# A change to a kernel

A Trainium2 kernel in raw Bass. Each change is traced through the code before it is run; then its result is given, and at the end why.

## The inputs

From the reference program:

~~~python
kernel_name = 'mk_flamingo_gated_d2_seqx_r8_ba0e2f'
~~~

The reference program's inputs, by name, type and shape:

~~~text
x: float32 [8, 56, 128]
ctx_1024: float32 [8, 1500, 128]
g_xattn: float32 [2]
g_ffn: float32 [2]
L0_ffn_w_q: float32 [128, 1024]
L0_ffn_keys: float32 [8, 32, 2, 64]
L0_ffn_w_down: float32 [8192, 128]
L0_ffn_w_up: float32 [8192, 128]
L1_xattn_Wq: float32 [128, 128]
L1_xattn_bq: float32 [128]
L1_xattn_Wk: float32 [128, 128]
L1_xattn_bk: float32 [128]
L1_xattn_Wv: float32 [128, 128]
L1_xattn_bv: float32 [128]
L1_xattn_Wo: float32 [128, 128]
L1_xattn_bo: float32 [128]
L1_ffn_W_router: float32 [128, 8]
L1_ffn_b_router: float32 [8]
L1_ffn_W1: float32 [8, 128, 512]
L1_ffn_b1: float32 [8, 512]
L1_ffn_W2: float32 [8, 512, 128]
L1_ffn_b2: float32 [8, 128]
~~~

## The kernel

This version passes the check below. Parts that the changes do not touch are left out, as marked.

~~~python
from contextlib import ExitStack
import concourse.bass as bass
from concourse import mybir
ALU = mybir.AluOpType
ACT = mybir.ActivationFunctionType
AX_X = mybir.AxisListType.X
F32 = mybir.dt.float32
BF16 = mybir.dt.bfloat16
F16 = mybir.dt.float16
I32 = mybir.dt.int32
U32 = mybir.dt.uint32
P = 128
BIG = 1.0e20
# ... lines 14 to 23 stand in the diff
    NS = NI // C
    assert NS * C == NI and NS < LB and D == P
    BS = LB * (NJ + NS - 2)
    assert NI <= 2048
    STEPS = NJ + NS - 1
    PADJ = NS - 1
    JW = NJ + PADJ
    SLOT = C + 1
    OFF = float(NS * SLOT + 1)
    NEVER = 4096.0
    assert 2 * LB * SLOT - OFF <= 2048
# ... lines 35 to 49 stand in the diff
    DH = D // NH
    HQ = NH * NJ
    NCH = -(-NI // P)
    VT, VTW = NH // 2, 2 * DH + 1
    VW = VT * VTW
    UNITS = NH // 2 * NPIECE
    PRODUCTS = ((0, 0), (1, 0), (2, 0), (0, 2), (0, 1), (1, 1))
    NPR = len(PRODUCTS) * 2 * DH
    KPIECE = 375
# ... lines 59 to 66 stand in the diff
    NE, F = W1.shape[0], W1.shape[2]
    FC = F // P
    TT = TOK // 4
    CUT = 3 * TT
    LN_COLS = ((0, TOK),) + 3 * ((0, CUT), (CUT, TOK))
    LN_BANK = (0, 0, 7, 0, 3, 0, 3)
    TILES = (range(3), range(3, 4))
    assert CUT % NJ == 0
    with ExitStack() as ctx:
        def sb(name, shape, dt=F32):
            return ctx.enter_context(nc.sbuf_tensor(name, shape, dt))
        def sem(name):
            return ctx.enter_context(nc.semaphore(name))
        banks = ctx.enter_context(nc.psum_tensor("banks", [P, 8, 512], F32))
        ps = [banks[:, i, :] for i in range(8)]
        ctxT = sb("ctxT", [P, NB * NI])
        N_DIST, N_NAT, N_JUMP, N_R = NB * BS + P, RING * NS * D, NJ * C, (STEPS + 1) * SLOT
        arena = sb("arena", [P, N_DIST + N_NAT + N_JUMP + N_R])
        o_nat, o_jump, o_R = N_DIST, N_DIST + N_NAT, N_DIST + N_NAT + N_JUMP
        dist = arena[0:C, 0:N_DIST]
        nat = arena[0:C, o_nat:o_jump].rearrange("c (r s d) -> c r s d", r=RING, s=NS)
        jump = arena[:, o_jump:o_R]
# ... lines 89 to 104 left out
        assert o_nv + N_B // 2 <= 10 * N_B
        gate = work[:, 10 * N_B:]
        taken = 0
        def later(rows, n, dt=F32):
            nonlocal taken
            words = n if dt == F32 else -(-n // 2)
            ap = work[0:rows, taken:taken + words]
            taken += words
# ... lines 113 to 123 stand in the diff
        G = 2 * DH
        meanw = sb("meanw", [P, P])
        ones = sb("ones", [P, P])
        blk = sb("blk", [P, P])
# ... lines 128 to 131 left out
        twice = sb("twice", [P, SLOT * 2])
        one16 = sb("one16", [P, P], F16)
        never16 = sb("never16", [P, P], F16)
        minusb = sb("minusb", [P, P], BF16)
        rowc2 = sb("rowc2", [C, NS])
        rowc21 = sb("rowc21", [C, NS])
        acc = sb("acc", [P, STEPS], F16)
        blk16 = sb("blk16", [P, P], F16)
# ... lines 140 to 142 left out
        hit_at = mring[:, NB * ZW:NB * ZW + 2 * SLOT]
        EB = work[0:C, 6 * N_B:6 * N_B + NB * ZW].rearrange("c (b j) -> c b j", b=NB)
        assert NB * ZW + 2 * SLOT <= 2 * N_B and NB * ZW <= 2 * N_B
        Pm = R[0:C, 0:2 * NS * 2 * NJ].rearrange("c (r s n) -> c r s n", r=2, s=NS)
        U = work[:, 8 * N_B:8 * N_B + NB // 2 * D].rearrange("p (t d) -> p t d", d=D)
        o_am = 8 * N_B + NB // 2 * D
# ... lines 149 to 152 left out
        x_tok = sb("x_tok", [TT, 4, D])
        xT = sb("xT", [P, TOK])
        xc = sb("xc", [P, TOK])
# ... lines 156 to 162 stand in the diff
        o_fold = N_R - 3 * FOLD
        wq_sb = R[:, o_fold:o_fold + FOLD]
        keyn = R[0:2 * NK, o_fold + FOLD:o_fold + 2 * FOLD].rearrange("k (c f) -> k c f", f=P)
# ... lines 166 to 168 left out
        kiota = later(TT, 2 * NHK * NK)
        mxs = sb("mxs", [TT, 4, 2 * NHK])
        ixs = sb("ixs", [TT, 4, 2 * NHK])
        score = sb("score", [TT, 4, NHK])
        idxf = sb("idxf", [TT, 4, NHK])
        idx = sb("idx", [TT, 4 * NHK], U32)
        hcol = sb("hcol", [TT, 4, NHK])
        gath = arena[0:TT, 0:4 * NHK * 2 * D].rearrange("p (t h d) -> p t h d", t=4, h=NHK)
# ... lines 177 to 216 left out
        W2s = arena[:, NE * F:2 * NE * F].rearrange("p (u d) -> p u d", d=D)
        assert 2 * NE * F <= N_DIST
        Wr = sb("Wr", [P, NE])
        brB = sb("brB", [TT, NE])
        b1s = sb("b1s", [P, NE * F // P])
        b2s = sb("b2s", [P, NE])
        eiota = sb("eiota", [TT, 4, NE])
        lg = later(TT, 6 * 4 * NE).rearrange("p (i n) -> p i n", i=6)
        rs = sb("rs", [TT, 8, 4])
        wparts = sb("wparts", [TT, 4, 3 * NE], BF16)
        wT = later(3 * NE, TOK, BF16)
        sele = prod[0:3 * NE, :].bitcast(BF16)[:, 0:NE * P].rearrange("p (e n) -> p e n", n=P)
        hT = arena[:, o_nat:o_nat + 4 * TOK].rearrange("p (r n) -> p r n", r=4)
# ... lines 230 to 244 stand in the diff
        s_std = sem("deviation_ready")
        s_xn = sem("normalized_ready")
# ... lines 247 to 258 stand in the diff
        s_dt = sem("distances_by_lane")
        s_dtc = sem("distances_by_lane_copied")
# ... lines 261 to 283 left out
        s_kd = [sem(f"key_parts_stored{r}") for r in range(KRING)]
# ... lines 285 to 343 left out
        s_hc = sem("hidden_copied")
        s_yu = sem("hidden_used")
# ... lines 346 to 371 stand in the diff
                sp.dma_start(key_parts[n // KPB, :, :, i:i + KPIECE].rearrange("x p i -> p x i"),
# ... lines 373 to 384 stand in the diff
            for a in range(2):
                for p in range(2):
                    sp.dma_start(keyn[NK * a:NK * (a + 1), 4 * p:4 * p + 4, 64 * a:64 * a + 64], kv[a, p]
                                 ).then_inc(s_keys, 16)
            sp.wait_ge(s_wz, 1)
            for dst, src in ((Wq_sb, Wq), (Wv_sb, Wv)):
                sp.dma_start(dst, src[:, :]).then_inc(s_w, 16)
            r = G
            for g in range(VT):
                q, half = 32 * (g % 4), g // 4
                sp.dma_start(WoAB[q:q + r, half, :], Wo[G * g:G * g + r, :]).then_inc(s_w, 16)
                sp.dma_start(bvAB[q:q + r, half:half + 1], bv[G * g:G * g + r].rearrange("(d a) -> d a", a=1)
                             ).then_inc(s_w, 16)
            sp.dma_start(Wr[:, :], W_router[:, :]).then_inc(s_w, 16)
            sp.dma_start(brB[:, :], bass.AP(tensor=b_router.tensor, offset=0, ap=[[0, TT], [1, NE]])
                         ).then_inc(s_w, 16)
            sp.dma_start(b2s[:, :], b2.rearrange("e d -> d e"), allow_slow_non_contiguous=True).then_inc(s_w, 16)
# ... lines 402 to 408 left out
            for r in range(KRING):
                sp.wait_ge(s_kd[r], 16 * len(range(r, NKP, KRING)))
            sp.wait_ge(s_vc, NCH // 4 * NB)
            for t in range(4):
                sp.wait_ge(s_gath[t], 16 * NHK)
            for b in range(2):
                load_key_parts(b)
            sp.wait_ge(s_otok, 4)
            load_key_parts(2)
            for b in range(3, NB):
                sp.wait_ge(s_s2, NCH * (b - 2))
                load_key_parts(b)
            sp.wait_ge(s_s2, NCH * (NB - NB % 3))
            sp.dma_start(W1s, W1.rearrange("e d f -> d e f")).then_inc(s_w12, 16)
            sp.dma_start(W2s, W2.rearrange("e (c p) d -> p (e c) d", p=P)).then_inc(s_w12, 16)
            sp.wait_ge(s_fc, 1)
            sp.dma_start(out.rearrange("b j d -> (b j) d").rearrange("(t p) d -> p t d", t=4),
                         x_tok[:, :, :]).then_inc(s_out, 16)
            sp.wait_ge(s_out, 16)
        @block.gpsimd
        def _(pool):
            n = 0
            def done(ins):
                nonlocal n
                n += 1
                ins.then_inc(s_pool, 1)
# ... lines 435 to 438 left out
            done(nc.gpsimd.iota(twice[:, :], [[1, 2 * SLOT]], base=-int(OFF), channel_multiplier=0,
                                allow_small_or_imprecise_dtypes=True))
            done(nc.gpsimd.iota(rowc2[:, :], [[2 * SLOT, NS]], base=2 - int(OFF), channel_multiplier=2,
                                allow_small_or_imprecise_dtypes=True))
            pool.wait_ge(s_pool, n)
            done(nc.gpsimd.affine_select(out=ident[:, :], in_=ident[:, :], compare_op=ALU.not_equal, fill=1.0,
# ... lines 445 to 447 left out
            bv_ = blk[:, :].rearrange("p (b s) -> p b s", s=LB)
            done(nc.gpsimd.affine_select(out=bv_, in_=bv_, compare_op=ALU.is_ge, fill=0.0,
                                         base=0, pattern=[[-LB, NB], [0, LB]], channel_multiplier=1))
            pool.wait_ge(s_pool, n)
# ... lines 452 to 466 stand in the diff
            done2 = lambda ins: ins.then_inc(s_t, 1)
            pool.wait_ge(s_lane32, 1)
# ... lines 469 to 472 left out
            done2(nc.gpsimd.tensor_scalar(mku[:, :], mk2[:, :], -1.0, 1.0, ALU.mult, ALU.add))
            done2(nc.gpsimd.memset(bvAB[:, :], 0.0))
            pool.wait_ge(s_uT, 2)
            for r in range(KRING):
                pool.wait_ge(s_kd[r], 16 * len(range(r, NKP, KRING)))
# ... lines 478 to 505 left out
            nc.gpsimd.memset(ctxT[NPR:P, 0:2 * KPW], 1.0 + 0x3F80 / 2.0 ** 23).then_inc(s_one, 1)
# ... lines 507 to 525 left out
            for b in range(NB - 1):
# ... lines 527 to 532 left out
                step(nc.gpsimd.tensor_tensor(nd[:, :, :].rearrange("p i (a q) -> p (i a) q", a=2),
                                             m4[:, :, 0, :], m4[:, :, 1, :], ALU.add))
                nc.gpsimd.tensor_tensor(half(1), half(1), mku[:, 0:1].broadcast_to([P, 2 * NJ]), ALU.add
                                        ).then_inc(s_ndm, 1)
                pool.wait_ge(s_rcp, b + 1)
                step(nc.gpsimd.tensor_tensor(half(0), half(0), half(1), ALU.mult))
                nc.gpsimd.tensor_tensor(OAB[:, :, b * NJ:(b + 1) * NJ], half(0).rearrange("p (a q) -> p a q", a=2),
                                        bvAB[:, :].unsqueeze(2).broadcast_to([P, 2, NJ]), ALU.add
                                        ).then_inc(s_ob, 1)
        @block.scalar
        def _(act):
            act.dma_start(g4[:, 0:2], bass.AP(tensor=g_xattn.tensor, offset=0, ap=[[0, P], [1, 2]])
                          ).then_inc(s_small, 16)
            act.dma_start(g4[:, 2:4], bass.AP(tensor=g_ffn.tensor, offset=0, ap=[[0, P], [1, 2]])
# ... lines 547 to 585 stand in the diff
                    act.wait_ge(s_scan, DT_STEPS * (q - 1))
                nc.scalar.activation(dts[:, (q % 2) * PIECE:(q % 2 + 1) * PIECE], ps[q % 2][:, 0:PIECE],
                                     ACT.Copy).then_inc(s_dtc, 1)
            def key_step(n):
                if n < NKP:
                    act.wait_ge(s_kp, n + 1)
                    if n >= KRING:
                        act.wait_ge(s_kd[n % KRING], 16 * (n // KRING))
                    nc.scalar.activation(kq[n % KRING][:, 0, :], ps[KBANKS[n % KRING]][:, 0:KPIECE], ACT.Identity,
                                         bias=cols[:, 1:2]).then_inc(s_kx[0], 1)
                for x in (1, 2):
                    m = n - x
                    if 0 <= m < NKP:
                        act.wait_ge(s_kr[x - 1], m + 1)
                        nc.scalar.activation(kq[m % KRING][:, x, :], ps[KBANKS[m % KRING]][:, 0:KPIECE], ACT.Identity,
                                             bias=cols[:, 1:2]).then_inc(s_kx[x], 1)
            def rise_signs(k):
                act.wait_ge(s_rise, k + 1)
# ... lines 604 to 622 stand in the diff
            for n in range(NKP, NKP + 2):
                key_step(n)
            def path_starts(g):
                for s in range(NS):
                    i = g * NS + s
# ... lines 628 to 632 left out
            def path_sums(g):
                act.wait_ge(s_ex, g + 1)
                for par in range(2):
                    nc.scalar.activation(U[64 * par:64 * par + NJ, g, :], ps[SUM_BANK[g]][64 * par:64 * par + NJ, 0:D],
                                         ACT.Copy).then_inc(s_u, 1)
# ... lines 638 to 642 left out
            nc.scalar.activation(keyT[:, :], ps[7], ACT.Copy).then_inc(s_foldc, 1)
# ... lines 644 to 648 left out
            nc.scalar.activation(fold[:, :], ps[1], ACT.Copy).then_inc(s_fold_sb, 1)
            path_sums(2)
            path_sums(3)
            def deviation(k):
                lo, hi = LN_COLS[k]
# ... lines 654 to 656 left out
            for part, tiles in enumerate(TILES):
# ... lines 658 to 660 left out
                nc.scalar.activation(x_tok[:, t0:t1, :], ps[4 + part][0:TT, t0 * D:t1 * D].rearrange(
                    "p (t d) -> p t d", d=D), ACT.Copy).then_inc(s_xnc, 1)
# ... lines 663 to 686 left out
            def maxima_rows(b):
                act.wait_ge(s_nmt, b + 1)
                nc.scalar.activation(QP[NPR:NPR + 3, :, b, :], maxrows[b % 2], ACT.Copy).then_inc(s_nmc, 1)
# ... lines 690 to 742 left out
            nc.scalar.activation(wT, ps[2].bitcast(BF16)[0:3 * NE, 0:TOK], ACT.Copy).then_inc(s_wtc, 1)
            for e in range(NE):
# ... lines 745 to 749 left out
                nc.scalar.activation(wBs[:, e % 2, :], ps[3 + e % 2][:, 0:TOK], ACT.Copy).then_inc(s_wbc, 1)
# ... lines 751 to 754 left out
            nc.scalar.activation(x_tok[:, :, :], ps[1][0:TT, :].rearrange("p (t d) -> p t d", d=D), ACT.Copy
                                 ).then_inc(s_fc, 1)
        @block.vector
        def _(ve):
            n = 0
            def link(ins):
                nonlocal n
                n += 1
                ins.then_inc(s_dve, 1)
# ... lines 764 to 773 stand in the diff
            ve.wait_ge(s_pool, 6)
            link(nc.vector.tensor_scalar(lane_i[:, :], pidx[:, :], LB - 1, None, ALU.bitwise_and))
            nc.vector.tensor_scalar(rowc21[:, :], rowc2[:, :], 1.0, None, ALU.add)
# ... lines 777 to 784 left out
            nc.vector.memset(view(gate[:, :], [[SLOT, TB], [1, 1]]), -2.0 * NEVER)
            link(nc.vector.memset(R[:, 0:SLOT], BIG))
# ... lines 787 to 801 stand in the diff
                link(nc.vector.tensor_tensor(xc[:, lo:hi], xT[:, lo:hi], ps[LN_BANK[k]][:, lo:hi], ALU.subtract))
                nc.vector.tensor_tensor(xsq[:, lo:hi], xc[:, lo:hi], xc[:, lo:hi], ALU.mult).then_inc(s_cen, 1)
            def scale(k):
                lo, hi = LN_COLS[k]
# ... lines 806 to 850 stand in the diff
                    ve.wait_ge(s_uT, part + 1)
                    x4 = xT[:, :].rearrange("p (t a j) -> p t a j", a=2, j=NJ)[:, t0:t1, :, :]
                    nc.vector.scalar_tensor_tensor(
                        out=x4, in0=ps[(3, 6)[part]][:, :].rearrange("p (t a j) -> p t a j", a=2, j=64)[
                            :, t0:t1, :, 0:NJ], scalar=gt[:, 0:1], in1=x4, op0=ALU.mult, op1=ALU.add
                        ).then_inc(s_xr, 1)
                    ve.wait_ge(s_xr, part + 1)
                def choose(t):
                    ve.wait_ge(s_sim, t + 1)
                    sims = ps[t][0:TT, :].rearrange("p (g k) -> p g k", k=NK)
                    eq = prod[0:TT, 0:2 * NHK * NK]
                    eq3 = eq.rearrange("p (g k) -> p g k", k=NK)
                    link(nc.vector.tensor_reduce(mxs[:, t, :], sims, AX_X, ALU.max))
# ... lines 864 to 869 left out
                    nc.vector.tensor_scalar(idx[:, t * NHK:(t + 1) * NHK], idxf[:, t, :], float(NK * NK + NK), None,
                                            ALU.add).then_inc(s_idx, 1)
# ... lines 872 to 890 left out
                def down(t):
# ... lines 892 to 894 left out
                    nc.vector.tensor_reduce(hcol[:, t, :], pr, AX_X, ALU.add).then_inc(s_hcol, 1)
# ... lines 896 to 904 left out
                def add_memory(part):
                    lo, hi = LN_COLS[3 + part]
                    ve.wait_ge(s_oT, part + 1)
                    nc.vector.scalar_tensor_tensor(out=xT[:, lo:hi], in0=ps[(1, 6)[part]][:, lo:hi], scalar=gt[:, 2:3],
                                                   in1=xT[:, lo:hi], op0=ALU.mult, op1=ALU.add).then_inc(s_xr, 1)
# ... lines 910 to 921 left out
            def attention_layer():
# ... lines 923 to 1003 left out
                def add_attention(part):
                    lo, hi = LN_COLS[5 + part]
                    ve.wait_ge(s_wo, part + 1)
                    link(nc.vector.tensor_scalar(xc[:, lo:hi], ps[1][:, lo:hi], cols[:, 2:3], None, ALU.add))
                    nc.vector.scalar_tensor_tensor(out=xT[:, lo:hi], in0=xc[:, lo:hi], scalar=gt[:, 1:2],
                                                   in1=xT[:, lo:hi], op0=ALU.mult, op1=ALU.add).then_inc(s_xr, 1)
# ... lines 1010 to 1022 left out
            def expert_layer():
# ... lines 1024 to 1045 left out
                for part in range(3):
                    piece = wparts[:, :, part * NE:(part + 1) * NE]
# ... lines 1048 to 1064 left out
                nc.vector.scalar_tensor_tensor(out=xT[:, :], in0=xsq[:, :], scalar=gt[:, 3:4], in1=xT[:, :],
                                               op0=ALU.mult, op1=ALU.add).then_inc(s_xr, 1)
            shift = [LB - 1] + list(range(LB - 1)) + [2 * LB - 1] + list(range(LB, 2 * LB - 1))
            three = lambda a: a.rearrange("p (t c) -> p t c", c=C)
            def jump_inputs(k):
                t = k * TB
                nc.vector.tensor_tensor(three(left[k % 2]), R_slot(t, TB, 1, C), R_slot(t, TB, 0, C), ALU.is_lt)
                nc.vector.tensor_tensor(three(rise[k % 2]), R_slot(t + 1, TB, 0, C),
# ... lines 1073 to 1075 left out
                ve.wait_ge(s_sgn, k + 1)
                nc.vector.tensor_tensor(never[k % 2], rises, left[k % 2], ALU.is_lt).then_inc(s_nv, 1)
            def jump_targets(k):
# ... lines 1079 to 1085 stand in the diff
                nc.vector.tensor_tensor(m, R_slot(t, 1, 1, C), R_slot(t, 1, 0, C), ALU.min)
                link(nc.vector.stream_shuffle(R_slot(t + 1, 1, 0, 1), R_slot(t, 1, C, 1), shift))
                if t % DT_STEPS == 0:
                    ve.wait_ge(s_dtc, t // DT_STEPS + 1)
                d = dts[:, (t % (2 * DT_STEPS)) * C:(t % (2 * DT_STEPS) + 1) * C]
                nc.vector.tensor_tensor_scan(view(R, [[1, C]], (t + 1) * SLOT + 1), m, d,
                                             R[:, (t + 1) * SLOT:(t + 1) * SLOT + 1], ALU.min, ALU.add
                                             ).then_inc(s_scan, 1)
                if t % TB == 1 and t >= TB:
                    jump_inputs(t // TB - 1)
                if t % TB == 3 and t >= TB:
                    rows_not_left(t // TB - 1)
                if t % TB == 4 and t >= 2 * TB:
# ... lines 1099 to 1105 left out
            ve.wait_ge(s_carry, NTB)
            for t in range(STEPS - 1, 0, -1):
# ... lines 1108 to 1110 left out
                nc.vector.scalar_tensor_tensor(
# ... lines 1112 to 1114 left out
                    op0=ALU.is_equal, op1=ALU.mult, accum_out=acc[:, t - 1:t]).then_inc(s_hit, 1)
# ... lines 1116 to 1119 left out
            nc.vector.tensor_scalar(zt[:, :, STEPS:ZW], first[:, :].unsqueeze(2), 2.0 * (NS * SLOT - 1) - OFF, None,
                                    ALU.mult).then_inc(s_z, 1)
            ve.wait_ge(s_kd[KRING - 1], 16 * len(range(KRING - 1, NKP, KRING)))
            nc.vector.memset(U, 0.0)
            ve.wait_ge(s_eb, 1)
            for half in range(2):
                b0, b1 = half * NB // 2, (half + 1) * NB // 2
# ... lines 1127 to 1129 left out
            for i in range(NB // 2 * NS):
                g, s = i // NS, i % NS
# ... lines 1132 to 1139 left out
            ve.wait_ge(s_gate, 1)
            memory_layer()
            attention_layer()
# ... lines 1143 to 1154 stand in the diff
                                 ).then_inc(s_mean, 1)
            def variance_of(k):
                lo, hi = LN_COLS[k]
# ... lines 1158 to 1204 stand in the diff
                for i in range(DT_STEPS):
                    t = q * DT_STEPS + i
                    src = view(dist[:, :], [[JW - 1, P]], t + PADJ)
                    last = nc.tensor.transpose(ps[q % 2][:, i * C:(i + 1) * C], src, ident[0:C, 0:C])
                last.then_inc(s_dt, 1)
            def keys_of(n):
                if n >= KRING:
                    pe.wait_ge(s_kx[2], n - KRING + 1)
                nc.tensor.matmul(ps[KBANKS[n % KRING]][:, 0:KPIECE], Wk_sb[:, :],
                                 ctxT[:, n * KPIECE:(n + 1) * KPIECE], start=True, stop=False,
                                 skip_group_check=True).then_inc(s_kp, 1)
            def take_off(n, x):
                pe.wait_ge(s_kx[x], n + 1)
                nc.tensor.matmul(ps[KBANKS[n % KRING]][:, 0:KPIECE], minusb[:, :], kq[n % KRING][:, x, :],
                                 start=False, stop=(x == 1), skip_group_check=True).then_inc(s_kr[x], 1)
            def key_step(n):
                if n + 1 < NKP:
                    keys_of(n + 1)
                if n < NKP:
                    take_off(n, 0)
                if n >= 1:
                    take_off(n - 1, 1)
            def jump_codes(k):
                pe.wait_ge(s_nv, k + 1)
                if k >= 1:
                    pe.wait_ge(s_carry, k)
                inner = view(ps[3], [[SLOT, TB], [1, C]], 1)
                nc.tensor.matmul(ps[3][:, 0:TB * SLOT], one16[:, :], steps16[:, :], start=True, stop=False,
                                 skip_group_check=True)
# ... lines 1234 to 1254 stand in the diff
            key_step(NKP)
            for t in range(STEPS - 1, 0, -1):
                pe.wait_ge(s_hit, STEPS - t)
                nc.tensor.matmul(ps[2][:, t - 1:t], blk16[:, :], acc[:, t - 1:t], start=True, stop=True
                                 ).then_inc(s_hop, 1)
            pe.wait_ge(s_z, 1)
            for half in range(2):
                last = nc.tensor.matmul(ps[half][0:C, 0:NB // 2 * ZW], ones[:, 0:C],
# ... lines 1263 to 1266 left out
            pe.wait_ge(s_kx[2], NKP)
# ... lines 1268 to 1275 left out
            def sums(g, par):
                b = 2 * g + par
                if par == 0:
                    pe.wait_ge(s_pm, NS * (g + 1))
                pe.wait_ge(s_nat2[b], 16)
# ... lines 1281 to 1349 left out
            for part in range(2):
                lo, hi = LN_COLS[3 + part]
                pe.wait_ge(s_xn, 3 + part)
                nc.tensor.matmul(ps[2][:, lo:hi], Wq_sb, xnT[:, lo:hi], start=True, stop=True).then_inc(s_q, 1)
# ... lines 1354 to 1367 left out
            def project_output(part):
                lo, hi = LN_COLS[5 + part]
                pe.wait_ge(s_ob, hi // NJ)
# ... lines 1371 to 1395 left out
            def weigh_values(g):
# ... lines 1397 to 1401 left out
                for t in range(VT):
                    q, o = 32 * (t % 4), (t // 4) * 2 * NJ
                    v0 = (g * VT + t) * VTW
                    last = nc.tensor.matmul(ps[6 + b % 2][q:q + 32, o:o + 2 * NJ], vals[0:rows, v0:v0 + 32],
                                            Pt[0:rows, g % 2, 2 * t * NJ:2 * (t + 1) * NJ],
                                            start=(c == 0 and t < 4), stop=(c == NCH - 1),
                                            skip_group_check=True)
# ... lines 1409 to 1418 left out
            for b in range(NB):
                pe.wait_ge(s_nmc, b + 1)
                for c in range(NCH):
# ... lines 1422 to 1426 left out
                    for m in range(NH // 2):
                        if m % 4 == 0 and len(units) > 1:
                            row_scores(*units.pop(0))
                        bank = ps[2 + 2 * (g % 2) + m // (NH // 4)]
# ... lines 1431 to 1483 left out
            for i in range(NE * FC):
# ... lines 1485 to 1490 left out
                if i % FC == FC - 1:
# ... lines 1492 to 1497 left out
                    nc.tensor.matmul(ps[3 + e % 2][:, 0:TOK], sele[:, e, :], wT, start=True, stop=True
# ... lines 1499 to 1502 left out
            pe.wait_ge(s_xr, 7)
            for t in range(4):
# ... lines 1505 to 1511 stand in the diff
def kernel(**inputs):
    import numpy as np
    from concourse import bacc
# ... lines 1515 to 1520 stand in the diff
        a = np.ascontiguousarray(laid[name])
        arrays[f"in_{name}"] = a
        args.append(nc.dram_tensor(f"in_{name}", a.shape, mybir.dt.from_np(a.dtype), kind="ExternalInput").ap())
    shape = np.asarray(inputs["x"]).shape
    args.append(nc.dram_tensor("out_x", shape, mybir.dt.float32, kind="ExternalOutput").ap())
    build_gated_layers(nc, *args)
    r = run_bass_kernel_spmd(nc, [arrays], core_ids=[0])
    return r.results[0]["out_x"]
~~~

## The check

Each version is built for the chip and then run in the instruction-level simulator with its race detector on. The run must end, and the outputs must be finite and agree with the reference within bounds. A version can fail by a data race, a semaphore race, a deadlock, NaN or inf, wrong values, a read of memory that it has not written, or a refusal by the build. The simulator fills memory that was never written with NaN and refuses most reads of bytes that still belong to an earlier tile. The race detector takes semaphore waits and drains, with what follows from them, as order. Queue order serves between TensorE's matmuls and transposes, except in the row-tile case below; on another engine it does not order a compute instruction's write after an earlier compute instruction's read, whatever the distance. It also counts as data races, when nothing orders them, two engines on one PSUM bank and 32-partition quadrant, reads included; two matmuls from different row tiles of one tiling mode into one bank and quadrant; and two Pool instructions in which different Q7 cores both read or both write the same 16 partitions, the cores being counted from each operand's start partition. A wait on an engine's compute instruction covers its earlier compute instructions. Most reads of SBUF or PSUM bytes last written under another tensor's name are refused, padding included.

## Change 1, to the kernel above

~~~diff
--- before.py
+++ after.py
@@ -14,10 +14,10 @@
 EPS = 1.0e-5
 def view(ap, dims, offset=0):
     return bass.AP(tensor=ap.tensor, offset=ap.offset + offset, ap=[list(ap.ap[0])] + dims)
-def build_gated_layers(nc, x, ctx_in, g_xattn, g_ffn, w_q, keys, w_tab, Wq, bq, Wk, bk, Wv, bv, Wo, bo,
+def build_gated_layers(nc, x_T, ctx_T, ctx_nat, g_xattn, g_ffn, w_q, keys, w_tab, Wq, bq, Wk, bk, Wv, bv, Wo, bo,
                        W_router, b_router, W1, b1, W2, b2, out):
-    NB, NJ, D = x.shape
-    NI = ctx_in.shape[1]
+    NB, NJ, D = out.shape
+    NI = ctx_T.shape[1] // NB
     TOK = NB * NJ
     LB = P // NB
     C = 100
@@ -35,15 +35,17 @@
     PIECE = 500
     NPIECE = NI // PIECE
     SPP = PIECE // C
+    PAIRS = NB // 2
+    UN = NPIECE * PAIRS
+    J64 = P // 2
+    SQ_RING, D_RING = 3, 3
     TB = 5
     NTB = STEPS // TB
     assert NTB * TB == STEPS
     RING = 4
     KRING = 4
     HOPS_A_LOAD = 10
-    AHEAD = 3
     DT_STEPS = PIECE // C
-    JQ = NS * D + 3 * NS * NJ
     NHK, NK = keys.shape[0], keys.shape[1]
     FOLD = w_q.shape[1]
     NH = 16
@@ -59,8 +61,9 @@
     KPB = NI // KPIECE
     NKP = NB * KPB
     KBANKS = (4, 5, 6, 7)
-    FIRST = 4
-    assert KPIECE * KPB == NI and KRING == len(KBANKS) and NKP == 2 * FIRST + 2 * (NTB - 2)
+    KEYS_OF_CHUNK = [0, 1] + 7 * [3] + 5 * [2]
+    KEY_STEPS = [range(sum(KEYS_OF_CHUNK[:k]), sum(KEYS_OF_CHUNK[:k + 1])) for k in range(NTB)]
+    assert KPIECE * KPB == NI and KRING == len(KBANKS) and NKP == sum(KEYS_OF_CHUNK)
     MAXROW_AT = 10
     BESIDE = 3
     assert UNITS // BESIDE <= MAXROW_AT
@@ -113,11 +116,14 @@
             assert taken <= 10 * N_B + TB * SLOT
             return ap if dt == F32 else ap.bitcast(dt)
         steps16 = sb("steps16", [P, TB * SLOT], F16)
-        sq = jump[0:C, 0:NS * D]
-        absum = jump[0:C, NS * D:NS * D + 2 * NS * NJ].rearrange("c (a n) -> c a n", a=2)
-        dtmp = jump[0:C, NS * D + 2 * NS * NJ:NS * D + 3 * NS * NJ]
-        aa = sb("aa", [C, NB, NS])
-        bbB = jump[0:C, JQ:JQ + TOK]
+        o_sd = SQ_RING * 2 * PIECE
+        o_xm = o_sd + D_RING * PIECE
+        sqT = jump[:, 0:o_sd].rearrange("p (r h i) -> p r h i", r=SQ_RING, h=2)
+        sd = jump[:, o_sd:o_xm].rearrange("p (r i) -> p r i", r=D_RING)
+        xm2 = jump[:, o_xm:o_xm + NB * J64].rearrange("p (b j) -> p b j", b=NB)
+        xn2 = jump[:, o_xm + NB * J64:o_xm + 2 * NB * J64].rearrange("p (b j) -> p b j", b=NB)
+        assert o_xm + 2 * NB * J64 <= N_JUMP
+        bbc = sb("bbc", [P, PAIRS])
         ident = sb("ident", [P, P])
         Wk_sb = sb("Wk_sb", [P, D])
         key_parts = nc.dram_tensor("key_parts", (NB, 3, P, NI), BF16, kind="Internal").ap()
@@ -156,7 +162,6 @@
         xsq = sb("xsq", [P, TOK])
         rstd = sb("rstd", [P, TOK])
         xnT = sb("xnT", [P, TOK])
-        xm2 = jump[:, JQ + TOK:JQ + 2 * TOK]
         epsc = sb("epsc", [P, 1])
         pad0 = sb("pad0", [P, 1])
         SUM_BANK = (6, 7, 5, 4)
@@ -230,15 +235,15 @@
         wBs = arena[:, o_nat + 4 * TOK:o_nat + 6 * TOK].rearrange("p (r n) -> p r n", r=2)
         s_x = sem("x_loaded")
         s_small = sem("small_loaded")
-        s_nat = [sem(f"nat_loaded{r}") for r in range(NB)]
-        s_nat2 = [sem(f"nat_again{b}") for b in range(NB)]
+        s_ctx = [sem(f"context_piece_loaded{u}") for u in range(UN)]
+        s_mw = sem("mean_weights_ready")
+        s_xmz = sem("query_pads_zeroed")
+        s_nat2 = [sem(f"nat_loaded{b}") for b in range(NB)]
         s_pool = sem("pool_done")
         s_const = sem("constants_done")
         s_blk = sem("lanes_of_a_batch_in_float16")
         s_dve = sem("dve_done")
         s_act = sem("act_done")
-        s_xT = sem("xT_transposed")
-        s_xTe = sem("xT_copied")
         s_mean = sem("mean_ready")
         s_cen = sem("centred_squares_ready")
         s_var = sem("variance_ready")
@@ -247,12 +252,8 @@
         s_xm = sem("queries_scaled")
         s_bb = sem("query_norms_ready")
         s_bbe = sem("query_norms_copied")
-        s_ct = sem("context_transposed")
-        s_ctA = sem("context_copied_by_act")
-        s_ctV = sem("context_copied_by_dve")
         s_sq = sem("context_squared")
-        s_aa = sem("context_norms_ready")
-        s_ab = sem("norm_sums_ready")
+        s_turn = sem("distances_turned")
         s_dot = sem("dots_ready")
         s_d2 = sem("squared_distances_ready")
         s_dist = sem("distances_ready")
@@ -346,26 +347,19 @@
         s_yc = sem("expert_output_added")
         s_fT = sem("output_transposed")
         s_fc = sem("output_copied")
+        def piece(a, u):
+            n, g = u // PAIRS, u % PAIRS
+            return a.rearrange("p (b i) -> p b i", b=NB)[:, 2 * g:2 * g + 2, n * PIECE:(n + 1) * PIECE]
         R_slot = lambda k, n, lo, cnt: view(R[:, :], [[SLOT, n], [1, cnt]], k * SLOT + lo)
         block = ctx.enter_context(nc.Block())
         @block.sync
         def _(sp):
-            sp.dma_start(x_tok[:, :, :], x.rearrange("b j d -> (b j) d").rearrange("(t p) d -> p t d", t=4)
-                         ).then_inc(s_x, 16)
-            for b in range(NB):
-                if b >= RING:
-                    sp.wait_ge(s_ct, NPIECE * (b - RING + 1))
-                    sp.wait_ge(s_sq, b - RING + 1)
-                sp.dma_start(nat[:, b % RING, :, :], ctx_in[b].rearrange("(s c) d -> c s d", c=C)
-                             ).then_inc(s_nat[b], 16)
+            sp.dma_start(xT[:, :], x_T[:, :]).then_inc(s_x, 16)
+            for u in range(UN):
+                sp.dma_start(piece(ctxT, u), piece(ctx_T, u)).then_inc(s_ctx[u], 16)
             sp.dma_start(Wk_sb[:, :], Wk[:, :]).then_inc(s_wk, 16)
             for i, src in enumerate((bq, bk, bo)):
                 sp.dma_start(cols[:, i:i + 1], src.rearrange("(d a) -> d a", a=1)).then_inc(s_wk, 16)
-            for b in range(RING):
-                sp.wait_ge(s_ct, NPIECE * (b + RING + 1))
-                sp.wait_ge(s_sq, b + RING + 1)
-                sp.dma_start(nat[:, b, :, :], ctx_in[b].rearrange("(s c) d -> c s d", c=C)
-                             ).then_inc(s_nat2[b], 16)
             def store_keys(n):
                 sp.wait_ge(s_kx[2], n + 1)
                 i = n % KPB * KPIECE
@@ -373,12 +367,15 @@
                              kq[n % KRING]).then_inc(s_kd[n % KRING], 16)
             for n in range(NKP):
                 store_keys(n)
+                if n % 5 == 2 and n // 5 < RING:
+                    b = n // 5
+                    sp.dma_start(nat[:, b, :, :], ctx_nat[:, b, :, :]).then_inc(s_nat2[b], 16)
             sp.wait_ge(s_dt, NTB * TB // DT_STEPS)
             for b in range(RING, NB):
                 sp.wait_ge(s_hop, HOPS_A_LOAD * (b - RING) + 1)
                 o = (b - RING) * NS * D
                 sp.dma_start(dist[:, o:o + NS * D].rearrange("c (s d) -> c s d", d=D),
-                             ctx_in[b].rearrange("(s c) d -> c s d", c=C)).then_inc(s_nat2[b], 16)
+                             ctx_nat[:, b, :, :]).then_inc(s_nat2[b], 16)
             sp.wait_ge(s_keyz, 1)
             sp.dma_start(wq_sb[:, :], w_q[:, :]).then_inc(s_keys, 16)
             kv = keys.rearrange("(m a) k p f -> a p k m f", a=2)
@@ -452,15 +449,6 @@
             nc.gpsimd.affine_select(out=bv_, in_=bv_, compare_op=ALU.is_ge, fill=0.0,
                                     base=LB - 1, pattern=[[LB, NB], [0, LB]], channel_multiplier=-1
                                     ).then_inc(s_const, 1)
-            pool.wait_ge(s_bbe, 1)
-            for b in range(NB):
-                pool.wait_ge(s_aa, b + 1)
-                if b >= 2:
-                    pool.wait_ge(s_d2, b - 1)
-                nc.gpsimd.tensor_tensor(
-                    absum[:, b % 2, :].rearrange("c (s j) -> c s j", j=NJ),
-                    aa[:, b, :].unsqueeze(2).broadcast_to([C, NS, NJ]),
-                    bbB[:, b * NJ:(b + 1) * NJ].unsqueeze(1).broadcast_to([C, NS, NJ]), ALU.add).then_inc(s_ab, 1)
             pool.wait_ge(s_rise, NTB)
             nc.gpsimd.memset(keyn, 0.0).then_inc(s_keyz, 1)
             s_t = s_tabs
@@ -547,39 +535,23 @@
                           ).then_inc(s_small, 16)
             act.wait_ge(s_small, 32)
             nc.scalar.activation(gt[:, :], g4[:, :], ACT.Tanh).then_inc(s_gate, 1)
-            act.wait_ge(s_xT, 1)
-            nc.scalar.activation(xT[:, :], ps[0][:, 0:TOK], ACT.Copy).then_inc(s_xTe, 1)
-            def first_pieces(b):
-                for n in range(NPIECE - 1):
-                    act.wait_ge(s_ct, NPIECE * b + n + 1)
-                    nc.scalar.activation(ctxT[:, b * NI + n * PIECE:b * NI + (n + 1) * PIECE],
-                                         ps[1 + n][:, 0:PIECE], ACT.Copy).then_inc(s_ctA, 1)
-            def squares(b):
-                act.wait_ge(s_nat[b], 16)
-                if b >= 1:
-                    act.wait_ge(s_aa, b)
-                nc.scalar.activation(sq[:, :], nat[:, b % RING, :, :].rearrange("c s d -> c (s d)"), ACT.Square
-                                     ).then_inc(s_sq, 1)
-            def dist_of(b):
-                act.wait_ge(s_d2, b + 1)
-                nc.scalar.activation(view(dist[:, :], [[JW, NS], [1, NJ]], b * BS + PADJ),
-                                     dtmp[:, :].rearrange("c (s j) -> c s j", j=NJ), ACT.Sqrt
+            def squares(u):
+                act.wait_ge(s_ctx[u], 16)
+                if u >= SQ_RING:
+                    act.wait_ge(s_dot, u - SQ_RING + 1)
+                nc.scalar.activation(sqT[:, u % SQ_RING, :, :], piece(ctxT, u), ACT.Square).then_inc(s_sq, 1)
+            def dist_of(u):
+                n, g = u // PAIRS, u % PAIRS
+                act.wait_ge(s_turn, u + 1)
+                nc.scalar.activation(view(dist[:, :], [[JW, SPP], [BS, 2], [1, NJ]], 2 * g * BS + n * SPP * JW + PADJ),
+                                     view(ps[2 + 4 * (u % 2)][0:C, :], [[P, SPP], [J64, 2], [1, NJ]]), ACT.Sqrt
                                      ).then_inc(s_dist, 1)
-            first_pieces(0)
             squares(0)
-            first_pieces(1)
             act.wait_ge(s_var, 1)
-            act.wait_ge(s_const, 3)
+            act.wait_ge(s_mw, 1)
             nc.scalar.activation(rstd[:, :], ps[0][:, 0:TOK], ACT.Sqrt, bias=epsc[:, 0:1]).then_inc(s_std, 1)
             squares(1)
-            for b in range(2, AHEAD):
-                first_pieces(b)
-                squares(b)
-            for b in range(NB):
-                dist_of(b)
-                if b + AHEAD < NB:
-                    first_pieces(b + AHEAD)
-                    squares(b + AHEAD)
+            squares(2)
             def lane_distances(q):
                 act.wait_ge(s_dt, q + 1)
                 if q >= 2:
@@ -604,19 +576,22 @@
                 if k >= 1:
                     act.wait_ge(s_nv, k)
                 nc.scalar.activation(rises, rise[k % 2][:, :], ACT.Sign).then_inc(s_sgn, 1)
-            lane_distances(0)
-            lane_distances(1)
+            for u in range(UN):
+                dist_of(u)
+                if u + SQ_RING < UN:
+                    squares(u + SQ_RING)
+                if u % PAIRS == 0 and u > 0:
+                    lane_distances(u // PAIRS - 1)
+                if u == 9:
+                    rise_signs(0)
+            lane_distances(2)
             act.wait_ge(s_wk, 16 * 4)
-            for i in range(2 * FIRST):
-                key_step(i)
-                if i == FIRST - 1:
-                    lane_distances(2)
-            rise_signs(0)
+            key_step(0)
             lane_distances(3)
             for k in range(2, NTB):
                 rise_signs(k - 1)
-                key_step(2 * FIRST + 2 * (k - 2))
-                key_step(2 * FIRST + 2 * (k - 2) + 1)
+                for i in KEY_STEPS[k]:
+                    key_step(i)
                 if k + 2 < NTB:
                     lane_distances(k + 2)
             rise_signs(NTB - 1)
@@ -764,10 +739,12 @@
                 ve.wait_ge(s_dve, n)
             nc.vector.memset(meanw[:, :], 1.0 / D)
             nc.vector.memset(ones[:, :], 1.0)
-            nc.vector.memset(epsc[:, :], EPS)
+            nc.vector.memset(epsc[:, :], EPS).then_inc(s_mw, 1)
+            nc.vector.memset(xm2, 0.0)
+            nc.vector.memset(xn2, 0.0).then_inc(s_xmz, 1)
             nc.vector.memset(e_last[:, :], 2.0 * (NS * SLOT - 1) - OFF)
             nc.vector.memset(view(dist[:, :], [[BS, NB], [JW, NS], [1, PADJ]]), BIG)
-            nc.vector.memset(view(dist[:, :], [[BS, NB], [1, BS - NS * JW]], NS * JW), BIG)
+            nc.vector.memset(view(dist[:, :], [[BS, NB], [1, BS - NS * JW + 1]], NS * JW - 1), BIG)
             nc.vector.memset(dist[:, NB * BS:NB * BS + P], BIG)
             link(nc.vector.memset(gate[:, :], 0.0))
             nc.vector.memset(pad0[:, :], 0.0).then_inc(s_const, 1)
@@ -787,15 +764,6 @@
             link(nc.vector.tensor_scalar(R[:, 0:1], lane[:, :], 0.0, BIG, ALU.is_gt, ALU.mult))
             link(nc.vector.scalar_tensor_tensor(out=twice[:, :], in0=lane[:, 0:1].broadcast_to([P, 2 * SLOT]),
                                                 scalar=2.0 * SLOT, in1=twice[:, :], op0=ALU.mult, op1=ALU.add))
-            nc.vector.tensor_scalar(steps16[:, :].rearrange("p (t c) -> p t c", c=SLOT),
-                                    view(twice[:, :], [[0, TB], [2, SLOT]]), -1.0, None, ALU.add
-                                    ).then_inc(s_const, 1)
-            ve.wait_ge(s_const, 3)
-            ve.wait_ge(s_pool, 9)
-            nc.vector.tensor_copy(one16[:, :], ident[:, :])
-            nc.vector.tensor_scalar(minusb[:, :], ident[:, :], -1.0, None, ALU.mult)
-            nc.vector.tensor_scalar(never16[:, :], ident[:, :], -NEVER, None, ALU.mult)
-            nc.vector.tensor_copy(blk16[:, :], blk[:, :]).then_inc(s_blk, 1)
             def centre(k):
                 lo, hi = LN_COLS[k]
                 ve.wait_ge(s_mean, k + 1)
@@ -806,45 +774,38 @@
                 ve.wait_ge(s_std, k + 1)
                 link(nc.vector.reciprocal(rstd[:, lo:hi], rstd[:, lo:hi]))
                 nc.vector.tensor_tensor(xnT[:, lo:hi], xc[:, lo:hi], rstd[:, lo:hi], ALU.mult).then_inc(s_xn, 1)
-            def row_squares(b):
-                ve.wait_ge(s_sq, b + 1)
-                nc.vector.tensor_reduce(aa[:, b, :], sq[:, :].rearrange("c (s d) -> c s d", d=D), AX_X, ALU.add
-                                        ).then_inc(s_aa, 1)
-            def last_piece(b):
-                ve.wait_ge(s_ct, NPIECE * (b + 1))
-                nc.vector.tensor_copy(ctxT[:, b * NI + 2 * PIECE:(b + 1) * NI], ps[3][:, 0:PIECE]
-                                      ).then_inc(s_ctV, 1)
-            last_piece(0)
             centre(0)
-            last_piece(1)
-            row_squares(0)
+            nc.vector.tensor_scalar(steps16[:, :].rearrange("p (t c) -> p t c", c=SLOT),
+                                    view(twice[:, :], [[0, TB], [2, SLOT]]), -1.0, None, ALU.add
+                                    ).then_inc(s_const, 1)
+            ve.wait_ge(s_const, 3)
+            ve.wait_ge(s_pool, 9)
+            nc.vector.tensor_copy(one16[:, :], ident[:, :])
+            nc.vector.tensor_scalar(minusb[:, :], ident[:, :], -1.0, None, ALU.mult)
+            nc.vector.tensor_scalar(never16[:, :], ident[:, :], -NEVER, None, ALU.mult)
+            nc.vector.tensor_copy(blk16[:, :], blk[:, :]).then_inc(s_blk, 1)
             ve.wait_ge(s_std, 1)
-            for k, (lo, hi) in enumerate(((0, NJ), (NJ, TOK))):
+            ve.wait_ge(s_xmz, 1)
+            xn_b = xnT[:, :].rearrange("p (b j) -> p b j", j=NJ)
+            for b0, b1 in ((0, 2), (2, NB)):
+                lo, hi = b0 * NJ, b1 * NJ
                 link(nc.vector.reciprocal(rstd[:, lo:hi], rstd[:, lo:hi]))
                 link(nc.vector.tensor_tensor(xnT[:, lo:hi], xc[:, lo:hi], rstd[:, lo:hi], ALU.mult))
-                nc.vector.tensor_scalar(xm2[:, lo:hi], xnT[:, lo:hi], -2.0, None, ALU.mult).then_inc(s_xm, 1)
-            nc.vector.tensor_tensor(xsq[:, :], xnT[:, :], xnT[:, :], ALU.mult).then_inc(s_cen, 1)
-            last_piece(2)
-            row_squares(1)
+                nc.vector.tensor_scalar(xm2[:, b0:b1, 0:NJ], xn_b[:, b0:b1, :], -2.0, None, ALU.mult
+                                        ).then_inc(s_xm, 1)
+            nc.vector.tensor_tensor(xn2[:, :, 0:NJ], xn_b, xn_b, ALU.mult).then_inc(s_cen, 1)
             ve.wait_ge(s_bb, 1)
-            nc.vector.tensor_copy(bbB[:, :], ps[0][0:C, 0:TOK]).then_inc(s_bbe, 1)
-            def d2_of(b):
-                ve.wait_ge(s_dot, b + 1)
-                ve.wait_ge(s_ab, b + 1)
-                if b >= 1:
-                    ve.wait_ge(s_dist, b)
-                for part, (lo, hi) in enumerate(((0, 8), (8, NS))):
-                    bank = ps[4 + 2 * (b % 2) + part]
-                    last = nc.vector.tensor_tensor(dtmp[:, lo * NJ:hi * NJ], bank[0:C, 0:(hi - lo) * NJ],
-                                                   absum[:, b % 2, lo * NJ:hi * NJ], ALU.add)
-                link(last)
-                nc.vector.tensor_scalar(dtmp[:, :], dtmp[:, :], 0.0, None, ALU.max).then_inc(s_d2, 1)
-            for b in range(NB):
-                d2_of(b)
-                if b + AHEAD < NB:
-                    last_piece(b + AHEAD)
-                if b + AHEAD <= NB:
-                    row_squares(b + AHEAD - 1)
+            nc.vector.tensor_copy(bbc[:, :], ps[1][:, 0:PAIRS]).then_inc(s_bbe, 1)
+            ve.wait_ge(s_bbe, 1)
+            def d2_of(u):
+                ve.wait_ge(s_dot, u + 1)
+                if u >= D_RING:
+                    ve.wait_ge(s_turn, u - D_RING + 1)
+                g = u % PAIRS
+                nc.vector.tensor_scalar(sd[:, u % D_RING, :], ps[4 + u % 2][:, 0:PIECE], bbc[:, g:g + 1], 0.0,
+                                        ALU.add, ALU.max).then_inc(s_d2, 1)
+            for u in range(PAIRS + 1):
+                d2_of(u)
             def memory_layer():
                 def add_alignment(part):
                     t0, t1 = TILES[part][0], TILES[part][-1] + 1
@@ -1079,7 +1040,12 @@
                 ve.wait_ge(s_code, k + 1)
                 nc.vector.tensor_tensor_scan(where[:, k * TB * SLOT:(k + 1) * TB * SLOT], gate[:, :],
                                              ps[3][:, 0:TB * SLOT], 0.0, ALU.add, ALU.max).then_inc(s_carry, 1)
+            D2_AT = {2: 5, 4: 6, 5: 7, 7: 9, 9: 10, 10: 11}
             for t in range(STEPS):
+                if t in D2_AT:
+                    d2_of(D2_AT[t])
+                if t == 5:
+                    d2_of(8)
                 m = mring[:, (t % (2 * TB)) * C:(t % (2 * TB) + 1) * C]
                 if t >= 1:
                     ve.wait_ge(s_scan, t)
@@ -1143,12 +1109,6 @@
             expert_layer()
         @block.tensor
         def _(pe):
-            pe.wait_ge(s_x, 16)
-            pe.wait_ge(s_pool, 9)
-            pe.wait_ge(s_const, 3)
-            for t in range(4):
-                last = nc.tensor.transpose(ps[0][:, t * TT:(t + 1) * TT], x_tok[:, t, :], ident[0:TT, 0:TT])
-            last.then_inc(s_xT, 1)
             def mean_of(k):
                 lo, hi = LN_COLS[k]
                 nc.tensor.matmul(ps[LN_BANK[k]][:, lo:hi], meanw[:, :], xT[:, lo:hi], start=True, stop=True
@@ -1158,47 +1118,42 @@
                 pe.wait_ge(s_cen, k + 1 + (k > 0))
                 nc.tensor.matmul(ps[LN_BANK[k]][:, lo:hi], meanw[:, :], xsq[:, lo:hi], start=True, stop=True
                                  ).then_inc(s_var, 1)
-            def dots(b):
-                pe.wait_ge(s_ctA, (NPIECE - 1) * (b + 1))
-                pe.wait_ge(s_ctV, b + 1)
-                if b >= 2:
-                    pe.wait_ge(s_d2, b - 1)
-                for s in range(NS):
-                    bank, o = (ps[4 + 2 * (b % 2)], s) if s < 8 else (ps[5 + 2 * (b % 2)], s - 8)
-                    last = nc.tensor.matmul(bank[0:C, o * NJ:(o + 1) * NJ],
-                                            ctxT[:, b * NI + s * C:b * NI + (s + 1) * C],
-                                            xm2[:, b * NJ:(b + 1) * NJ], start=True, stop=True)
+            def dots(u):
+                n, g = u // PAIRS, u % PAIRS
+                pe.wait_ge(s_ctx[u], 16)
+                if u < 2:
+                    pe.wait_ge(s_xm, u + 1)
+                else:
+                    pe.wait_ge(s_d2, u - 1)
+                for h in range(2):
+                    nc.tensor.matmul(ps[4 + u % 2][h * J64:(h + 1) * J64, 0:PIECE], xm2[:, 2 * g + h, :],
+                                     piece(ctxT, u)[:, h, :], start=True, stop=False, skip_group_check=True)
+                pe.wait_ge(s_sq, u + 1)
+                for h in range(2):
+                    last = nc.tensor.matmul(ps[4 + u % 2][h * J64:(h + 1) * J64, 0:PIECE], ones[:, 0:J64],
+                                            sqT[:, u % SQ_RING, h, :], start=False, stop=True,
+                                            skip_group_check=True)
                 last.then_inc(s_dot, 1)
-            def context_rows(b):
-                pe.wait_ge(s_nat[b], 16)
-                for n in range(NPIECE):
-                    if b >= 1:
-                        if n < NPIECE - 1:
-                            pe.wait_ge(s_ctA, (NPIECE - 1) * (b - 1) + n + 1)
-                        else:
-                            pe.wait_ge(s_ctV, b)
-                    for i in range(SPP):
-                        last = nc.tensor.transpose(ps[1 + n][:, i * C:(i + 1) * C],
-                                                   nat[:, b % RING, n * SPP + i, :], ident[0:C, 0:C])
-                    last.then_inc(s_ct, 1)
-            pe.wait_ge(s_xTe, 1)
+            def turn(u):
+                pe.wait_ge(s_d2, u + 1)
+                if u >= 2:
+                    pe.wait_ge(s_dist, u - 1)
+                for s in range(SPP):
+                    last = nc.tensor.transpose(view(ps[2 + 4 * (u % 2)][0:C, :], [[1, P]], s * P),
+                                               sd[:, u % D_RING, s * C:(s + 1) * C], ident[:, :])
+                last.then_inc(s_turn, 1)
+            pe.wait_ge(s_mw, 1)
+            pe.wait_ge(s_x, 16)
             mean_of(0)
-            context_rows(0)
-            context_rows(1)
             variance_of(0)
-            context_rows(2)
-            for b in range(NB):
-                if b < 2:
-                    pe.wait_ge(s_xm, b + 1)
-                dots(b)
-                if b == 0:
-                    pe.wait_ge(s_cen, 2)
-                    nc.tensor.matmul(ps[0][0:C, 0:TOK], ones[:, 0:C], xsq[:, :], start=True, stop=True
-                                     ).then_inc(s_bb, 1)
-                if b + AHEAD < NB:
-                    context_rows(b + AHEAD)
-            pe.wait_ge(s_dist, NB)
-            pe.wait_ge(s_bbe, 1)
+            dots(0)
+            pe.wait_ge(s_cen, 2)
+            for g in range(PAIRS):
+                last = nc.tensor.matmul(ps[1][:, g:g + 1], xn2[:, 2 * g:2 * g + 2, :].rearrange("p b j -> p (b j)"),
+                                        ones[:, 0:1], start=True, stop=True)
+            last.then_inc(s_bb, 1)
+            pe.wait_ge(s_pool, 9)
+            pe.wait_ge(s_const, 3)
             def lane_columns(q):
                 if q >= 2:
                     pe.wait_ge(s_dtc, q - 1)
@@ -1234,21 +1189,26 @@
                 nc.tensor.matmul(inner, one16[:, :], left[k % 2], start=False, stop=False, skip_group_check=True)
                 nc.tensor.matmul(inner, never16[:, :], never[k % 2], start=False, stop=True, skip_group_check=True
                                  ).then_inc(s_code, 1)
-            lane_columns(0)
-            lane_columns(1)
+            for u in range(1, UN):
+                dots(u)
+                turn(u - 1)
+                if u % PAIRS == 0:
+                    pe.wait_ge(s_dist, u)
+                    lane_columns(u // PAIRS - 1)
+            turn(UN - 1)
             pe.wait_ge(s_wk, 16 * 4)
             pe.wait_ge(s_blk, 1)
+            pe.wait_ge(s_dist, UN)
+            lane_columns(2)
             keys_of(0)
-            for i in range(2 * FIRST):
-                key_step(i)
-                if i == FIRST - 1:
-                    lane_columns(2)
+            key_step(0)
             jump_codes(0)
             lane_columns(3)
             for k in range(2, NTB):
-                key_step(2 * FIRST + 2 * (k - 2))
-                jump_codes(k - 1)
-                key_step(2 * FIRST + 2 * (k - 2) + 1)
+                for i in KEY_STEPS[k]:
+                    key_step(i)
+                    if i == KEY_STEPS[k][0]:
+                        jump_codes(k - 1)
                 if k + 2 < NTB:
                     lane_columns(k + 2)
             jump_codes(NTB - 1)
@@ -1505,7 +1465,7 @@
                 last = nc.tensor.transpose(ps[1][0:TT, t * D:(t + 1) * D], xT[:, t * TT:(t + 1) * TT],
                                            ident[:, :])
             last.then_inc(s_fT, 1)
-_INS = ["x", "ctx_1024", "g_xattn", "g_ffn", "L0_ffn_w_q", "L0_ffn_keys", "w_tab",
+_INS = ["x_T", "ctx_T", "ctx_nat", "g_xattn", "g_ffn", "L0_ffn_w_q", "L0_ffn_keys", "w_tab",
         "L1_xattn_Wq", "L1_xattn_bq", "L1_xattn_Wk", "L1_xattn_bk", "L1_xattn_Wv", "L1_xattn_bv",
         "L1_xattn_Wo", "L1_xattn_bo", "L1_ffn_W_router", "L1_ffn_b_router", "L1_ffn_W1", "L1_ffn_b1",
         "L1_ffn_W2", "L1_ffn_b2"]
@@ -1515,6 +1475,10 @@
     from concourse.bass_utils import run_bass_kernel_spmd
     nc = bacc.Bacc("TRN2", target_bir_lowering=False, num_devices=1)
     laid = dict(inputs)
+    ctx = np.asarray(inputs["ctx_1024"])
+    laid["x_T"] = np.asarray(inputs["x"]).reshape(-1, P).T
+    laid["ctx_T"] = ctx.reshape(-1, P).T
+    laid["ctx_nat"] = ctx.reshape(ctx.shape[0], -1, 100, P).transpose(2, 0, 1, 3)
     laid["w_tab"] = np.concatenate([np.asarray(inputs["L0_ffn_w_down"]), np.asarray(inputs["L0_ffn_w_up"])], axis=1)
     arrays, args = {}, []
     for name in _INS:
~~~

### Trace

1. Diff inventory.
   - Arguments become x_T, ctx_T and ctx_nat; NB, NJ, D come from `out.shape`.
   - New constants include PAIRS, UN, J64, SQ_RING, D_RING, KEYS_OF_CHUNK and KEY_STEPS.
   - sq, absum, dtmp, aa, bbB and the old xm2 go. sqT, sd, xm2 and xn2 enter `jump`; bbc is a new tensor.
   - Semaphores s_ctx, s_mw, s_xmz and s_turn are added; s_nat, s_xT, s_xTe, s_ct, s_ctA, s_ctV, s_aa and s_ab go.
   - SP loads xT and the context pieces, and puts nat loads among the key stores. Pool loses absum.
   - ACT gets new squares and dist_of and interleaves lane_distances. DVE gets a pads memset, a longer tail memset, and d2_of inside the scan.
   - PE gets dots (banks 4,5), turn (banks 2,3 or 6,7), bb (bank 1) and a new key schedule.

2. Sizes. The old assert gives 32 = 8 + 2(NTB-2) with NB=8, so NTB=14, STEPS=70, NI=1500, NS=15, NJ=56, LB=16, BS=1104, JW=70. `sum(KEYS_OF_CHUNK)` = 0+1+21+10 = 32 = NKP, over 14 entries. UN=12. In `jump`: o_sd=3000, o_xm=4500, end 4500+1024=5524 <= 5600.

3. Host layout. ctx_T column b*1500+i matches `piece`. ctx_nat is [100,8,15,128], and `ctx_nat[:, b, :, :]` has nat's shape. `_INS` order matches the signature. `piece(ctxT, u)` calls rearrange on the tensor handle rather than on a slice. The printed lines show no rule against it, so the verdict does not rest on it.

4. Start. PE waits `s_mw` (meanw, ones and epsc, earlier on DVE) and `s_x`, then runs mean_of(0). DVE runs `centre(0)` before its `s_const` wait, and PE needs no s_const for the mean or variance, so there is no cycle. ACT's Sqrt has `s_var` and `s_mw`. The DVE pads memset is separated from the xm2 and xn2 writes by `ve.wait_ge(s_xmz, 1)`. `s_xm` covers the memsets for PE. s_cen reaches 1 by centre and 2 by xn2, as PE expects.

5. Query norms. The stationary operand is a contiguous [128,128] piece of xn2 and the moving one is ones[128,1], so ps[1][h*64+j, g] holds the norm. Four start=True matmuls share bank 1, but each clears bits, not data, as the Trainium skill's PSUM page states, and none accumulates later. bbc is copied and waited on with `s_bbe`.

6. dots(u). Two 64-column outputs go at partitions 0 and 64, each start=True, then two start=False. Does the second first_mm wipe the first half? The zero region is bank by written quadrants: quadrants 0-1 against 2-3. The halves are independent, and the ones matmul adds the context squares. 500 columns fit one bank. Both halves use all 128 rows, so there are no different row tiles. Reuse of bank 4+u%2 waits `s_d2 >= u-1`, i.e. d2_of(u-2). The sqT slot waits `s_dot >= u-2`; the sd slot waits `s_turn >= u-2`. Each names exactly the previous user.

7. turn(u). Five [100,128] outputs at offsets 0..512 are 640 columns. Is a bank crossed? s=3 ends at 512 and s=4 begins at 512, the next bank's start, so each transpose stays in one bank. ACT reads both banks in one instruction, which the Trainium skill's advanced page allows on trn2. turn(u) waits `s_dist >= u-1`, so the pair's previous reader is done. ident is covered by s_pool 9 and s_const 3 before the loop.

8. dist layout. dist_of(u) writes (2g+h)*1104 + (5n+s)*70 + 14 + j, the old formula. lane_columns(0) now runs after only n=0. Which elements does it read? Lane s reads s*70+14+(t-s): for t<=4, either s<=4 (n=0, written) or one of 14 pads. The idle lane 15 at t=0 reads 1049, which is d[14][55], written only by n=2. The longer memset starts at NS*JW-1 = 1049, so it reads BIG instead of NaN. lane_columns(1), t=5..9, needs s<=9, done at `s_dist >= 8`.

9. Does ACT's later write at 1049 race that read, or the memset? dist_of(8) waits s_turn>=9. turn(8) is issued at u=9, after lane_columns(0) and (1), and a wait on it covers earlier PE work. The memset precedes every d2_of on DVE. Likewise dist_of(4) waits turn(4), issued after lane_columns(0). Lane 15 carries about 2e20 instead of 1e20 into lane 0's border: still never the minimum.

10. Deadlock, first trips. DVE does d2_of(0..4), then at t=0 needs s_dtc 1, from ACT at u=4 after dist_of(4). turn(4) is at PE u=5, needing d2(3), squares(5) (ACT u=2) and d2(4). All are available.
   - t=2 runs d2(5), t=4 d2(6), t=5 d2(7) and d2(8), then waits s_dtc 2. That comes from ACT u=8 after dist_of(8); turn(8) needs dots(9), which needs d2(7) and squares(9) (ACT u=6). It closes.

11. t=8 waits s_sgn 1. ACT gives it at u=9 after dist_of(9), needing d2(9), done at t=7; s_rise came at t=6. t=9 and t=10 run d2(10) and d2(11) before s_dtc 3 is needed. That needs dist_of(11), turn(11) and lane_columns(2), and ACT's s_scan>=5. All of 0..11 occur once. No cycle.

12. Key schedule. PE key_step(n) issues keys_of(n+1), needing s_kx[2] >= n-2, given by ACT key_step(n-1). ACT key_step(n) needs s_kp n+1 and take_offs of PE key_step(n-1). At k=2 PE does step 1, jump_codes(1), then 2,3. s_nv 2 comes at t=13 from rise_signs(1), which ACT issues before step 1. lane_distances(3) needs PE jump_codes(0) (s_nv at t=8) and s_scan 10. Last chunk k=13 is steps 30,31, then 32,33 as before.

13. Bank handover. keys_of(0) (bank 4) and jump_codes (bank 3) follow `s_dist >= UN` and all s_d2 waits. lane_columns use banks 0,1 after their readers, which the s_d2 and s_dist chain covers.

14. Overlap with scan buffers. The scans now run while sqT and sd live in `jump`. The definitions of dts, mring, left and rise are left out; the printed mring and never size asserts are stated in units of work's N_B, so nothing shown puts them in `jump`.

15. Removed waits. nat loads now hit bytes with no earlier user. Pool's `s_rise` wait still guards keyn. x_tok is written by ACT before later use. Semaphores: 15 added, 15 removed.

16. Weighing. Ring waits, banks and the schedule all close. The riskiest access is lane 15's early read at 1049, closed by the memset from `NS * JW - 1` and by s_turn order. The residual doubt is unseen aliasing and the handle's rearrange. The expectation is that the version passes.

Verdict before the run: it passes the check (chance of passing: 77 in 100).

### Result

The version passed the check. It also gave the right result on a Trainium2 chip.

## Why change 1 passed

A near version produced NaN or inf:

~~~text
NonfiniteError: banks has 800 nan elements, 1.25%
~~~

From that version to this one:

~~~diff
--- before.py
+++ after.py
@@ -583,8 +583,9 @@
                 if u % PAIRS == 0 and u > 0:
                     lane_distances(u // PAIRS - 1)
+                if u == 9:
+                    rise_signs(0)
             lane_distances(2)
             act.wait_ge(s_wk, 16 * 4)
             key_step(0)
-            rise_signs(0)
             lane_distances(3)
             for k in range(2, NTB):
@@ -744,5 +745,5 @@
             nc.vector.memset(e_last[:, :], 2.0 * (NS * SLOT - 1) - OFF)
             nc.vector.memset(view(dist[:, :], [[BS, NB], [JW, NS], [1, PADJ]]), BIG)
-            nc.vector.memset(view(dist[:, :], [[BS, NB], [1, BS - NS * JW]], NS * JW), BIG)
+            nc.vector.memset(view(dist[:, :], [[BS, NB], [1, BS - NS * JW + 1]], NS * JW - 1), BIG)
             nc.vector.memset(dist[:, NB * BS:NB * BS + P], BIG)
             link(nc.vector.memset(gate[:, :], 0.0))
~~~

The riskiest step is starting `lane_columns(0)` after four distance pieces instead of all of them. Lane p of a batch reads `dist` at 69p + t + 14. For lanes 0 to 14 with t <= 4 that is either a pad or a value from piece n=0. Idle lane 15 at t=0 reads 1035 + 14 = 1049, the slot of s=14, j=55, which only n=2 writes, in `dist_of(8)` to `dist_of(11)`. The memset from `NS * JW - 1` puts BIG there first; in `lane_columns(0)`, lane 15 from t=1 reads 1050 onward, the old tail.

The near version's memset began at 1050. Its message, "800 nan elements, 1.25%", fits exactly: 8 batches with one lane each, times C=100 columns of one step, is 800 of the 128 × 500 = 64000 elements of a `lane_columns` output. The message names `banks`, not the instruction, but the count pins it. The rule is the checker's: memory never written holds NaN.

The other differing line guards a deadlock (not run). With `rise_signs(0)` after `key_step(0)`, the vector engine at t=8 would wait `s_sgn` while `d2_of(10)` and `d2_of(11)` stand at t=9 and t=10; ACT would be in `dist_of(10)`, needing `d2_of(10)` through `s_turn`.

The trace in hindsight. The forecast was right. Step 8 decided it: it found lane 15's read of 1049 and the lengthened memset that covers it, and step 9 ordered the later real write after that read. Step 11 traced `rise_signs(0)` at u=9, the other line that differs from the near version. Step 3 left open whether `piece` may call rearrange on the `ctxT` handle, and step 14 rested on left-out definitions of `dts`, `left`, `rise` and the rings; the passing run and the chip result settle both for this kernel.

To carry over. When a consumer is moved ahead of part of its producer, compute every address it reads, idle lanes included, and check that each was written or padded before that point; also check that no wait in the interleaved queues precedes work that its signal depends on.
